# A change to a kernel

A Trainium2 kernel in raw Bass. Each change is traced through the code before it is run; then its result is given, and at the end why.

## The inputs

From the reference program:

~~~python
kernel_name = 'mk_xattn_ffn_d1_seqx_r4_87dd29'
~~~

The reference program's inputs, by name, type and shape:

~~~text
x: float32 [4, 512, 512]
ctx_1024: float32 [4, 512, 256]
L0_xattn_in_proj_w: float32 [512, 256]
L0_xattn_conv_w: float32 [512, 4]
L0_xattn_conv_b: float32 [512]
L0_xattn_x_proj_w: float32 [48, 512]
L0_xattn_dt_proj_w: float32 [512, 16]
L0_xattn_dt_proj_b: float32 [512]
L0_xattn_A_log: float32 [512, 16]
L0_xattn_D: float32 [512]
L0_ffn_w_gate: float32 [2048, 512]
L0_ffn_w_up: float32 [2048, 512]
L0_ffn_w_down: float32 [512, 2048]
L0_ffn_ln_weight: float32 [2048]
~~~

## The kernel

This version passes the check below. Parts that the changes do not touch are left out, as marked.

~~~python
from contextlib import ExitStack
import concourse.bass as bass
from concourse import mybir
F32 = mybir.dt.float32
BF16 = mybir.dt.bfloat16
ALU = mybir.AluOpType
ACT = mybir.ActivationFunctionType
AX = mybir.AxisListType
P = 128
NB, L, E = 4, 512, 512
DM, DS, DR, TAPS = 256, 16, 16, 4
KE = E // P
KL = L // P
KM = DM // P
INNER = 2048
KI = INNER // P
NJ = INNER // 512
TILES = NB * KL
B_AT, C_AT, XD = 32, 48, 64
LN_EPS, Q_EPS, RMS_EPS = 1e-5, 1e-5, 1e-6
MAGIC = 1.5 * 2.0 ** 23
WELEMS = float(INNER * E)
class Steps:
    def __init__(self, eng, sem, started):
        self.eng, self.sem, self.started, self.base, self.n = eng, sem, started, 0, 0
    def done(self, ins):
        ins.then_inc(self.sem, 1)
        self.n += 1
    def wait(self):
        value = self.base + self.n
        value = value if isinstance(value, int) else self.eng.compute_val(value)
        self.eng.wait_ge(self.started, 1)
        self.eng.wait_ge(self.sem, value)
    def enter(self, i, each):
        self.start, self.base, self.n, self.each = self.base + self.n, self.base + self.n + i * each, 0, each
    def leave(self, times):
        assert self.n == self.each, f"{self.n} steps in the loop's body"
        self.base, self.n = self.start + times * self.each, 0
def mixer_ffn(nc, x, ctx_t, in_t, conv_w, conv_b, xp_t, dt_t, dt_b, a_log, d_skip, w_all, ln_w, out):
    es = ExitStack()
    with es:
        def sb(name, shape, dt=F32):
            return es.enter_context(nc.sbuf_tensor(name, shape, dt))
        def sem(name):
            return es.enter_context(nc.semaphore(name))
        arena = sb("arena", [P, 200 * 256])
        def part(at, kib):
            return arena[:, at * 256:(at + kib) * 256]
        delta_u = part(0, 64).rearrange("p (b w k l) -> p b w k l", b=NB, w=2, k=KE)
        turned = part(64, 32).rearrange("p (b k e) -> p b k e", b=NB, k=KL)
        ctx = part(96, 16).rearrange("p (k n) -> p k n", k=KM)
        xp_s = part(112, 1).rearrange("p (k n) -> p k n", k=KE)
        in_s = part(113, 4).rearrange("p (k n) -> p k n", k=KM)
# ... lines 54 to 64 stand in the diff
        hs = part(128, 16).rearrange("p (s k l) -> p s k l", s=2, k=KE)
        ps_ = part(144, 16).rearrange("p (s k l) -> p s k l", s=2, k=KE)
        c_bc = part(160, 4).rearrange("p (s l) -> p s l", s=2)
        wg = part(0, 16).bitcast(BF16).rearrange("p (k n) -> p k n", k=4)
        wu = part(16, 16).bitcast(BF16).rearrange("p (k n) -> p k n", k=4)
        wd = part(32, 16).bitcast(BF16).rearrange("p (k n) -> p k n", k=KI)
        q1T = part(48, 16).bitcast(BF16).rearrange("p (b k n) -> p b k n", b=NB, k=KE)
        xt = part(96, 8).rearrange("p (k n) -> p k n", k=4)
        zh = part(104, 8).rearrange("p (k n) -> p k n", k=4)
        tt = part(112, 8).rearrange("p (k n) -> p k n", k=4)
# ... lines 75 to 84 left out
        ident = sb("ident", [P, P])
        identb = sb("identb", [P, P], BF16)
        ones = sb("ones", [P, P])
        diag_d = sb("diag_d", [P, KE, P])
        bT = sb("bT", [P, NB, KL, DS])
        a_neg = sb("a_neg", [P, KE, DS])
        cw = sb("cw", [P, KE, TAPS])
        cb = sb("cb", [P, KE])
# ... lines 93 to 99 stand in the diff
        mv = sb("mv", [P, 4, 2])
        var_e, rstd, scl, bia, am4, s4 = [sb(n, [P, 4]) for n in ("var_e", "rstd", "scl", "bia", "am4", "s4")]
        gsc, usc, ssq, amax, msq, rms, crm, mx, aq, dsc = [
            sb(n, [P, TILES]) for n in ("gsc", "usc", "ssq", "amax", "msq", "rms", "crm", "mx", "aq", "dsc")]
        ps = es.enter_context(nc.psum_tensor("ps", [P, 8, 512], F32))
        ps_q = ps[:, 6:8, :].rearrange("p a n -> p (a n)").bitcast(BF16).rearrange("p (k n) -> p k n", k=KI)
# ... lines 106 to 114 stand in the diff
            g_psum u_psum sg_ready h_ready ssq_ready p2_ready msq_ready rms_ready aq_ready tq_ready q_ready
            qT_psum qT_ready down_psum fin_done dve_steps act_steps pool_steps""".split()
# ... lines 117 to 123 stand in the diff
            eng.wait_ge(S["started"], 1)
            for name, v in zip(waits[0::2], values):
                eng.wait_ge(S[name] if isinstance(name, str) else name, v)
        block = es.enter_context(nc.Block())
        @block.sync
# ... lines 129 to 136 stand in the diff
                load(dsk[:], d_skip.rearrange("(k p) -> p k", p=P), "consts_loaded")
            load(a_neg[:], a_log.rearrange("(k p) n -> p k n", p=P), "consts_loaded")
            sp.wait_ge(S["started"], 1)
            xp_v = xp_t.rearrange("(k p) n -> p k n", p=P)
            load(xp_s[:, :, 0:DR], xp_v[:, :, 0:DR], "consts_loaded")
            load(xp_s[:, :, B_AT:XD], xp_v[:, :, DR:DR + 2 * DS], "consts_loaded")
            load(dt_s[0:DR, :], dt_t, "consts_loaded")
            load(dt_s[DR:DR + 1, :], dt_b.rearrange("(a n) -> a n", a=1), "consts_loaded")
# ... lines 145 to 163 stand in the diff
                        sp.wait_ge(S["p_ready"], b * (2 * DS) + j * 4 + 2 * s + 6)
                        sp.dma_start(c_bc[:, s, :], c_dram[b, j * 2 + s, :].partition_broadcast(P)
                                     ).then_inc(c_loaded[s], 16)
            def load_w(dst, first, s):
                load(dst, wq_dram[first:first + 4, :, :].rearrange("k p n -> p k n"), s)
            load_c(0)
            load_c(1)
            sp.wait_ge(S["y_kept"], 1)
            load_w(part(0, 16).bitcast(BF16).rearrange("p (k n) -> p k n", k=4), 0, "wg_loaded")
            load_c(2)
            sp.wait_ge(S["y_kept"], 2)
            load_w(part(16, 16).bitcast(BF16).rearrange("p (k n) -> p k n", k=4), 4, "wu_loaded")
            load_c(3)
            sp.wait_ge(S["y_kept"], 3)
            load_w(part(32, 16).bitcast(BF16).rearrange("p (k n) -> p k n", k=4), 8, "wd_loaded")
            sp.wait_ge(S["y_kept"], 4)
            x_v = x.rearrange("b (k p) n -> p b k n", p=P)
            out_v = out.rearrange("b (k p) n -> p (b k) n", p=P)
            def load_x(b):
                load(xt, x_v[:, b, :, :], "x_loaded")
            def store_out(t, s):
                sp.wait_ge(S["fin_done"], t + 2)
                sp.dma_start(out_v[:, t, :], o_s[:, s, :]).then_inc(out_stored[s], 16)
            load_x(0)
            with sp.Fori(0, NB - 1) as b:
                sp.wait_ge(S["x1_ready"], b + 1)
# ... lines 190 to 193 left out
                store_out(t, t % 2)
            for s in range(2):
                sp.wait_ge(out_stored[s], 16 * (TILES // 2) + 16)
        @block.gpsimd
# ... lines 198 to 206 stand in the diff
            own.done(nc.gpsimd.memset(ident[:], 0.0))
            own.wait()
# ... lines 209 to 238 stand in the diff
                        k = b * DS + j * 2 + s
                        pool.wait_ge(c_loaded[s], (b * (DS // 2) + j + 1) * 16)
                        hold(pool, "y_added", k + 1)
                        for half in range(2):
                            hold(pool, "scan_done", k * 4 + 2 * half + 2 + PRIME)
                            nc.gpsimd.tensor_tensor(
                                ps_[:, s, 2 * half:2 * half + 2, :], hs[:, s, 2 * half:2 * half + 2, :],
                                c_bc[:, s:s + 1, :].to_broadcast([P, 2, L]), ALU.mult).then_inc(S["p_ready"], 1)
            def power(i, dst, src):
                nc.gpsimd.tensor_tensor(dst, src, mhalf[:, 0:src.shape[1]], ALU.pow).then_inc(S["rstd_ready"], 1)
# ... lines 249 to 255 stand in the diff
                power(1, rstd[:], var_e[:])
            def tile(t, s, chain):
                if chain:
                    hold(pool, "msq_ready", t)
                    nc.gpsimd.tensor_tensor(rms[:, bass.ds(t - 1, 1)], msq[:, bass.ds(t - 1, 1)], mhalf[:, 0:1],
                                            ALU.pow).then_inc(S["rms_ready"], 1)
                if s is not None:
                    hold(pool, "h_ready", t * 4 + 6, "q_ready", t + 1)
                    nc.gpsimd.tensor_tensor(p2[:, s, :], h2[:, s, :], lnw, ALU.mult).then_inc(S["p2_ready"], 1)
            hold(pool, "lnw_loaded", 16)
# ... lines 266 to 269 left out
            with pool.Fori(0, NB - 1) as b:
# ... lines 271 to 276 left out
            tile(14, 0, True)
            tile(15, 1, True)
            tile(16, None, True)
        @block.scalar
# ... lines 281 to 298 stand in the diff
                hold(act, "xT_psum", b + 1)
# ... lines 300 to 322 stand in the diff
                        k = b * DS + j * 2 + s
                        hold(act, "dBu_ready", k * 4 + 4)
                        for i in range(KL):
                            nc.scalar.activation(dB[:, s, i, :], turned[:, b, i, :], ACT.Copy,
                                                 scale=bT[:, b, i, bass.ds(j * 2 + s, 1)]).then_inc(S["dB_ready"], 1)
                        for i in range(KE):
                            hold(act, "scan_done", k * 4 + i + 1)
                            nc.scalar.activation(dA[:, s, i, :], delta_u[:, b, 0, i, :], ACT.Exp,
                                                 scale=a_neg[:, i, bass.ds(j * 2 + s, 1)]).then_inc(S["dA_ready"], 1)
# ... lines 332 to 341 stand in the diff
                    nc.scalar.activation(zh[:, i, :], turned[:, b, i, :], ACT.Identity, bias=bia[:, i:i + 1],
                                         scale=rstd[:, i:i + 1]).then_inc(S["xn_ready"], 1)
            def keep_q1(b):
                hold(act, "q1T_psum", b + 1)
                nc.scalar.activation(q1T[:, b, :, :], ps_q.rearrange("p k n -> p (k n)").rearrange(
                    "p (k n) -> p k n", k=KE), ACT.Copy).then_inc(S["q1T_ready"], 1)
            def tile(t, s, chain, turn):
                for j in range(NJ):
                    if s is not None:
                        hold(act, "g_psum", t * 4 + j + 1,
                             "h_ready", t * 4 + j + 1)
                        nc.scalar.activation(sg[:, j % 2, :], ps[:, j % 2, :], ACT.Silu,
                                             scale=gsc[:, bass.ds(t, 1)]).then_inc(S["sg_ready"], 1)
                    if j == 1 and turn is not None:
                        hold(act, "qT_psum", t - 1)
                        nc.scalar.activation(q2T[:, turn, :, :], ps_q, ACT.Copy).then_inc(S["qT_ready"], 1)
                    if j == 3 and chain is not None:
                        hold(act, "aq_ready", t)
                        nc.scalar.activation(p2[:, chain, :], p2[:, chain, :], ACT.Identity, bias=magic[:],
                                             scale=aq[:, bass.ds(t - 1, 1)]).then_inc(S["tq_ready"], 1)
                if s is not None:
                    hold(act, "h_ready", t * 4 + 6)
                    nc.scalar.activation(sq_out, h2[:, s, :], ACT.Square,
                                         accum_out=ssq[:, bass.ds(t, 1)]).then_inc(S["ssq_ready"], 1)
            gate(0)
            norm2(0)
            keep_q1(0)
# ... lines 369 to 375 stand in the diff
                tile(b * 4 + 3, 1, 0, 1)
# ... lines 377 to 383 stand in the diff
            tile(17, None, None, 1)
        @block.vector
        def _(dve):
            own = Steps(dve, S["dve_steps"], S["started"])
            def step(ins):
                own.done(ins)
# ... lines 390 to 395 stand in the diff
            nc.vector.memset(xp_s, 0.0).then_inc(S["started"], 1)
            step(nc.vector.memset(ones[:], 1.0))
# ... lines 398 to 459 stand in the diff
                for i in range(KE):
                    dve.wait_ge(S["dA_ready"], k * 4 + i + 1)
                    dve.wait_ge(S["dBu_ready"], k * 4 + i + 1 + PRIME)
                    nc.vector.tensor_tensor_scan(out=hs[:, s, i, :], data0=dA[:, s, i, :], data1=ps[:, 4 + i, :],
                                                 initial=0.0, op0=ALU.mult, op1=ALU.add).then_inc(S["scan_done"], 1)
            def keep_y(b):
                dve.wait_ge(S["y_added"], b * DS + DS + 2)
                nc.vector.tensor_copy(turned[:, b, :, :], ps[:, 0:4, :]).then_inc(S["y_kept"], 1)
            scan(0, 0, 0)
            scan(0, 0, 1)
            with dve.Fori(1, DS // 2) as j:
                for s in range(2):
                    scan(0, j, s)
            with dve.Fori(1, NB) as b:
# ... lines 474 to 476 left out
                with dve.Fori(1, DS // 2) as j:
                    for s in range(2):
                        scan(b, j, s)
            keep_y(NB - 1)
            def stats(src):
                for i in range(4):
                    own.done(nc.vector.bn_stats(bst[:, i, :], src[:, i, :]))
                own.wait()
                for i in range(4):
                    own.done(nc.vector.bn_aggr(mv[:, i, :], bst[:, i, :]))
                own.wait()
                nc.vector.tensor_scalar(var_e[:], mv[:, :, 1], LN_EPS, None, ALU.add).then_inc(S["var_ready"], 1)
            def gate(b):
# ... lines 490 to 502 stand in the diff
                hold(dve, "x1_ready", b + 1)
                stats(turned[:, b, :, :])
                dve.wait_ge(S["rstd_ready"], b * 2 + 2)
                nc.vector.scalar_tensor_tensor(out=bia[:], in0=mv[:, :, 0], scalar=-1.0, in1=rstd[:], op0=ALU.mult,
                                               op1=ALU.mult).then_inc(S["bias2_ready"], 1)
                dve.wait_ge(S["xn_ready"], b * 4 + 4)
                step(nc.vector.tensor_reduce(out=am4[:], in_=zh, axis=AX.X, op=ALU.max, apply_absolute_value=True))
                step(nc.vector.tensor_scalar(am4[:], am4[:], Q_EPS, None, ALU.max))
                step(nc.vector.reciprocal(s4[:], am4[:]))
                step(nc.vector.tensor_scalar(s4[:], s4[:], 127.0, None, ALU.mult))
                step(nc.vector.tensor_scalar(gsc[:, bass.ds(b * 4, 4)], am4[:], 1.0 / 127.0, wmean[:, 0:1], ALU.mult,
                                             ALU.mult))
                step(nc.vector.tensor_scalar(usc[:, bass.ds(b * 4, 4)], am4[:], 1.0 / 127.0, wmean[:, 1:2], ALU.mult,
                                             ALU.mult))
                for i in range(4):
                    own.done(nc.vector.tensor_scalar(tt[:, i, :], zh[:, i, :], s4[:, i:i + 1], MAGIC, ALU.mult,
                                                     ALU.add))
                own.wait()
                nc.vector.tensor_scalar(q1, tt, MAGIC, 127.0, ALU.subtract, ALU.min).then_inc(S["q1_ready"], 1)
            def tile(t, s, chain, last):
                one, two = bass.ds(t - 1, 1), bass.ds(t - 2, 1)
                for j in range(NJ):
                    if s is not None:
                        dve.wait_ge(S["sg_ready"], t * 4 + j + 1)
                        dve.wait_ge(S["u_psum"], t * 4 + j + 1)
                        nc.vector.tensor_tensor(h2[:, s, j * 512:(j + 1) * 512], sg[:, j % 2, :], ps[:, 2 + j % 2, :],
                                                ALU.mult).then_inc(S["h_ready"], 1)
                    if chain is not None and j == 0:
                        dve.wait_ge(S["ssq_ready"], t)
                        step(nc.vector.tensor_scalar(msq[:, one], ssq[:, one], usc[:, one], 1.0 / INNER, ALU.mult,
                                                     ALU.mult))
                        nc.vector.tensor_scalar(msq[:, one], msq[:, one], usc[:, one], RMS_EPS, ALU.mult,
                                                ALU.add).then_inc(S["msq_ready"], 1)
                    if chain is not None and j == 1:
                        dve.wait_ge(S["p2_ready"], t)
                        step(nc.vector.tensor_reduce(out=amax[:, one], in_=p2[:, chain, :], axis=AX.X, op=ALU.max,
                                                     apply_absolute_value=True))
                    if chain is not None and j == 2:
                        dve.wait_ge(S["rms_ready"], t)
                        step(nc.vector.tensor_tensor(crm[:, one], rms[:, one], usc[:, one], ALU.mult))
                        step(nc.vector.tensor_scalar(mx[:, one], amax[:, one], crm[:, one], Q_EPS, ALU.mult, ALU.max))
                        step(nc.vector.reciprocal(aq[:, one], mx[:, one]))
                        nc.vector.tensor_scalar(aq[:, one], aq[:, one], crm[:, one], 127.0, ALU.mult,
                                                ALU.mult).then_inc(S["aq_ready"], 1)
                        step(nc.vector.tensor_scalar(dsc[:, one], mx[:, one], 1.0 / 127.0, wmean[:, 2:3], ALU.mult,
                                                     ALU.mult))
                    if last is not None and j == 3:
                        dve.wait_ge(S["down_psum"], t - 1)
                        dve.wait_ge(out_stored[last], ((t - 2) // 2) * 16 + 16 if isinstance(t, int)
                                    else (t - 2 - last) * 8 + 16)
                        nc.vector.scalar_tensor_tensor(
                            out=o_s[:, last, :], in0=ps[:, 4, :], scalar=dsc[:, two],
                            in1=part(64, 32)[:, bass.ds((t - 2) * 512, 512)], op0=ALU.mult,
                            op1=ALU.add).then_inc(S["fin_done"], 1)
                    if chain is not None and j == 3:
                        dve.wait_ge(S["tq_ready"], t)
                        nc.vector.tensor_scalar(q2[:, chain, :], p2[:, chain, :], MAGIC, 127.0, ALU.subtract,
                                                ALU.min).then_inc(S["q_ready"], 1)
            gate(0)
            norm2(0)
# ... lines 563 to 569 stand in the diff
                tile(b * 4 + 3, 1, 0, 1)
                tile(b * 4 + 4, 0, 1, 0)
                tile(b * 4 + 5, 1, 0, 1)
            own.leave(NB - 1)
            tile(14, 0, 1, 0)
            tile(15, 1, 0, 1)
            tile(16, None, 1, 0)
            tile(17, None, None, 1)
        @block.tensor
        def _(pe):
# ... lines 580 to 600 stand in the diff
                last.then_inc(S["xdbl_psum"], 1)
                hold(pe, "xdbl_ready", b + 1)
                for k in range(KL):
                    last = nc.tensor.transpose(ps[:, 5, k * XD:(k + 1) * XD], xdbl[0:XD, k * P:(k + 1) * P],
# ... lines 605 to 631 stand in the diff
                for c in range(KL):
                    last = nc.tensor.transpose(ps[:, 4 + i, c * P:(c + 1) * P], dB[:, s, c, i * P:(i + 1) * P],
                                               ident[:])
                last.then_inc(S["dBu_ready"], 1)
            def add(k, s, i, stop):
                pe.wait_ge(S["p_ready"], k * 2 + i // 2 + 1 + PRIME)
                last = mm(ps[:, i, :], ident[:], ps_[:, s, i, :], start=False, stop=stop)
                if i == KE - 1:
                    last.then_inc(S["y_added"], 1)
            def batch(b, first, last_batch):
                if not first:
                    pe.wait_ge(S["y_kept"], b)
                for i in range(KE):
                    mm(ps[:, i, :], diag_d[:, i, :], delta_u[:, b, 1, i, :], start=True, stop=False)
                with pe.Fori(0, DS // 2 - 1) as j:
                    for s in range(2):
                        for i in range(KE):
                            turn(b * DS + j * 2 + s + 2, s, i)
                            add(b * DS + j * 2 + s, s, i, False)
                for s in range(2):
                    for i in range(KE):
                        if not last_batch:
                            turn(b * DS + DS + s, s, i)
                        add(b * DS + DS - 2 + s, s, i, s == 1)
            for s in range(2):
                for i in range(KE):
                    turn(s, s, i)
            batch(0, True, False)
            with pe.Fori(1, NB - 1) as b:
                batch(b, False, False)
            batch(NB - 1, False, True)
            def gate(b):
                pe.wait_ge(S["yg_ready"], b + 1)
                for i in range(KL):
                    for k in range(KE):
                        last = nc.tensor.transpose(ps[:, 4 + i, k * P:(k + 1) * P], yg[:, k, i * P:(i + 1) * P],
                                                   ident[:])
                last.then_inc(S["yT_psum"], 1)
            def turn_q1(b):
                pe.wait_ge(S["q1_ready"], b + 1)
                q1_ps = ps_q.rearrange("p k n -> p (k n)").rearrange("p (k n) -> p k n", k=KE)
                for k in range(KE):
                    for i in range(KL):
                        last = nc.tensor.transpose(q1_ps[:, k, i * P:(i + 1) * P], q1[:, i, k * P:(k + 1) * P],
                                                   identb[:])
                last.then_inc(S["q1T_psum"], 1)
            def tile(t, b, i, s, down, gated=None):
                for j in range(NJ):
                    if s is not None:
                        pe.wait_ge(S["h_ready"], t * 4 + j + 1)
                        for bank, w, done in ((j % 2, wg, "g_psum"), (2 + j % 2, wu, "u_psum")):
                            for c in range(KE):
                                last = mm(ps[:, bank, :], q1T[:, b, c, i * P:(i + 1) * P],
                                          w[:, c, j * 512:(j + 1) * 512], start=(c == 0), stop=(c == KE - 1))
                            last.then_inc(S[done], 1)
                    if j == 0 and down is not None:
# ... lines 688 to 690 left out
                        for c in range(KI):
                            last = nc.tensor.transpose(ps_q[:, c, :], q2[:, down, c * P:(c + 1) * P], identb[:])
                        last.then_inc(S["qT_psum"], 1)
                    if j == 2 and down is not None:
                        pe.wait_ge(S["qT_ready"], t - 1)
                        pe.wait_ge(S["fin_done"], t - 1)
                        for c in range(KI):
                            last = mm(ps[:, 4, :], q2T[:, down, c, :], wd[:, c, :], start=(c == 0),
                                      stop=(c == KI - 1))
                        last.then_inc(S["down_psum"], 1)
            pe.wait_ge(S["y_kept"], NB)
# ... lines 702 to 708 left out
            with pe.Fori(0, NB - 1) as b:
# ... lines 710 to 748 left out
~~~

## The check

Each version is built for the chip and then run in the instruction-level simulator with its race detector on. The run must end, and the outputs must be finite and agree with the reference within bounds. A version can fail by a data race, a semaphore race, a deadlock, NaN or inf, wrong values, a read of memory that it has not written, or a refusal by the build. The simulator fills memory that was never written with NaN and refuses most reads of bytes that still belong to an earlier tile.

## Change 1, to the kernel above

~~~diff
--- before.py
+++ after.py
@@ -54,11 +54,12 @@
         dt_s = part(117, 2)
         xdbl = part(144, 2)
         dt_lo = part(146, 2)
-        th_s = part(120, 8)
+        corr_s = part(120, 8)
         e_s = part(128, 8)
         w_s = part(136, 8)
         du_s = part(152, 8).rearrange("p (k l) -> p k l", k=KE)
-        wq_stage = part(160, 8).bitcast(BF16).rearrange("p (s n) -> p s n", s=2)
+        w_junk = part(148, 4).bitcast(BF16)
+        wq_stage = part(96, 16).bitcast(BF16).rearrange("p (k n) -> p k n", k=4)
         wt = part(168, 32).rearrange("p (k n) -> p k n", k=4)
         dA = part(96, 16).rearrange("p (s k l) -> p s k l", s=2, k=KE)
         dB = part(112, 16).rearrange("p (s k e) -> p s k e", s=2, k=KL)
@@ -93,7 +94,7 @@
         dsk = sb("dsk", [P, KE])
         magic = sb("magic", [P, 1])
         mhalf = sb("mhalf", [P, 4])
-        wstat = sb("wstat", [P, 3])
+        wstat = sb("wstat", [P, 3 * 4])
         wmean = sb("wmean", [P, 3])
         winv = sb("winv", [P, 3])
         bst = sb("bst", [P, 4, 6])
@@ -106,9 +107,9 @@
         c_dram = nc.dram_tensor("c_rows", [NB, DS, L], F32).ap()
         wq_dram = nc.dram_tensor("w_ternary", [12, P, INNER], BF16).ap()
         names = """consts_loaded ctx_loaded started consts_set act_consts dve_consts
-            in_proj_done tap0_done conv_steps tanh_done u_ready xdbl_psum xdbl_ready dt_lo_ready xT_psum bT_ready
+            in_proj_done tap0_done conv_steps u_ready xdbl_psum xdbl_ready dt_lo_ready xT_psum bT_ready
             v_psum exp_ready w_ready ln_ready corr_ready sum_ready delta_ready du_ready duT_psum duT_ready c_stored
-            w_loaded w_summed w_total w_mean_done w_scaled w_clamped w_staged
+            w_summed w_summed_act w_total w_mean_done w_inv_ready w_scaled w_cut w_staged a_ready
             dA_ready dB_ready dBu_ready scan_done p_ready y_added y_kept
             lnw_loaded wg_loaded wu_loaded wd_loaded x_loaded var_ready rstd_ready zh_ready zt_ready sz_ready yg_ready
             yT_psum x1_ready xn_ready q1_ready q1T_psum q1T_ready bias_ready bias2_ready
@@ -117,7 +118,8 @@
         S = {n: sem(n) for n in names}
         c_loaded = [sem("c_loaded0"), sem("c_loaded1")]
         out_stored = [sem("out_stored0"), sem("out_stored1")]
-        wq_stored = [sem("wq_stored0"), sem("wq_stored1")]
+        w_loaded = [sem(f"w_loaded{k}") for k in range(4)]
+        wq_stored = [sem(f"wq_stored{k}") for k in range(4)]
         PRIME = 8
         def hold(eng, *waits):
             values = [v if isinstance(v, int) else eng.compute_val(v) for v in waits[1::2]]
@@ -129,8 +131,8 @@
         def _(sp):
             def load(dst, src, s):
                 sp.dma_start(dst, src).then_inc(S[s], 16)
+            load(in_s, in_t.rearrange("(k p) n -> p k n", p=P), "ctx_loaded")
             load(ctx, ctx_t.rearrange("(k p) n -> p k n", p=P), "ctx_loaded")
-            load(in_s, in_t.rearrange("(k p) n -> p k n", p=P), "ctx_loaded")
             load(cw[:], conv_w.rearrange("(k p) n -> p k n", p=P), "consts_loaded")
             with nc.allow_non_contiguous_dma("one column for each channel"):
                 load(cb[:], conv_b.rearrange("(k p) -> p k", p=P), "consts_loaded")
@@ -145,19 +147,27 @@
             def store_c(b):
                 sp.wait_ge(S["xdbl_ready"], b + 1)
                 sp.dma_start(c_dram[b, :, :], xdbl[C_AT:XD, :]).then_inc(S["c_stored"], 16)
-            with sp.Fori(0, 3) as w:
-                hold(sp, "w_staged", w * 4 + 1)
-                load(wt, w_all[bass.ds(w * 4, 4), :, :].rearrange("k p n -> p k n"), "w_loaded")
-                store_c(w)
+            def load_weight(w):
                 for k in range(4):
-                    hold(sp, "w_staged", w * 4 + k + 2)
-                    sp.dma_start(wq_dram[w * 4 + k, :, :], wq_stage[:, k % 2, :]).then_inc(wq_stored[k % 2], 16)
+                    sp.dma_start(wt[:, k, :], w_all[w * 4 + k, :, :]).then_inc(w_loaded[k], 16)
+            load_weight(0)
+            def store_weight(w, more):
+                for k in range(4):
+                    if more:
+                        hold(sp, "w_cut", w * 4 + k + 5)
+                        sp.dma_start(wt[:, k, :], w_all[w * 4 + k + 4, :, :]).then_inc(w_loaded[k], 16)
+                    hold(sp, "w_staged", w * 4 + k + 1)
+                    sp.dma_start(wq_dram[w * 4 + k, :, :], wq_stage[:, k, :]).then_inc(wq_stored[k], 16)
+            store_c(0)
+            with sp.Fori(0, 2) as w:
+                store_c(w + 1)
+                store_weight(w, True)
             store_c(3)
-            sp.wait_ge(S["w_staged"], 13)
+            store_weight(2, False)
             load(lnw, ln_w.partition_broadcast(P), "lnw_loaded")
             sp.wait_ge(S["c_stored"], 16 * 5)
-            for s in range(2):
-                sp.wait_ge(wq_stored[s], 16 * 6 + 16)
+            for s in range(4):
+                sp.wait_ge(wq_stored[s], 16 * 3 + 16)
             def load_c(b):
                 with sp.Fori(0, DS // 2) as j:
                     for s in range(2):
@@ -198,9 +208,8 @@
         def _(pool):
             own = Steps(pool, S["pool_steps"], S["started"])
             pool.sem_inc(S["p_ready"], PRIME)
-            pool.sem_inc(S["w_staged"], 1)
-            pool.sem_inc(wq_stored[0], 16)
-            pool.sem_inc(wq_stored[1], 16)
+            for k in range(4):
+                pool.sem_inc(wq_stored[k], 16)
             pool.sem_inc(S["c_stored"], 16)
             pool.sem_inc(out_stored[0], 16)
             pool.sem_inc(out_stored[1], 16)
@@ -209,30 +218,23 @@
             nc.gpsimd.affine_select(out=ident[:], in_=ident[:], compare_op=ALU.not_equal, fill=1.0, base=0,
                                     pattern=[[-1, P]], channel_multiplier=1).then_inc(S["consts_set"], 1)
             nc.gpsimd.memset(mhalf[:], -0.5).then_inc(S["consts_set"], 1)
-            def prepare(b):
+            def one_plus_e(b):
                 hold(pool, "exp_ready", b + 1)
                 nc.gpsimd.tensor_scalar(w_s, e_s, 1.0, 1.0, ALU.mult, ALU.add).then_inc(S["w_ready"], 1)
+            def delta_du(b):
                 hold(pool, "sum_ready", b + 1)
                 nc.gpsimd.tensor_tensor(delta_u[:, b, 0, :, :].rearrange("p k l -> p (k l)"),
-                                        delta_u[:, b, 0, :, :].rearrange("p k l -> p (k l)"), e_s,
+                                        delta_u[:, b, 0, :, :].rearrange("p k l -> p (k l)"), corr_s,
                                         ALU.subtract).then_inc(S["delta_ready"], 1)
-                hold(pool, "delta_ready", b + 1)
+                hold(pool, "delta_ready", b + 1,
+                     "duT_psum", b + 1)
                 nc.gpsimd.tensor_tensor(du_s, delta_u[:, b, 0, :, :], delta_u[:, b, 1, :, :],
                                         ALU.mult).then_inc(S["du_ready"], 1)
-            def weights(w):
-                hold(pool, "w_scaled", w + 1)
-                for k in range(4):
-                    nc.gpsimd.tensor_scalar(wt[:, k, :], wt[:, k, :], MAGIC + 1.0, MAGIC - 1.0, ALU.min,
-                                            ALU.max).then_inc(S["w_clamped"], 1)
-                for k in range(4):
-                    hold(pool, "w_clamped", w * 4 + k + 1,
-                         wq_stored[k % 2], w * 32 + k // 2 * 16 + 16)
-                    nc.gpsimd.tensor_scalar(wq_stage[:, k % 2, :], wt[:, k, :], -MAGIC, 1.0, ALU.add,
-                                            ALU.mult).then_inc(S["w_staged"], 1)
+            one_plus_e(0)
             with pool.Fori(0, NB - 1) as b:
-                prepare(b)
-                weights(b)
-            prepare(NB - 1)
+                delta_du(b)
+                one_plus_e(b + 1)
+            delta_du(NB - 1)
             with pool.Fori(0, NB) as b:
                 with pool.Fori(0, DS // 2) as j:
                     for s in range(2):
@@ -249,7 +251,7 @@
             def gate(b):
                 hold(pool, "var_ready", b * 2 + 1)
                 power(0, rstd[:], var_e[:])
-                hold(pool, "sz_ready", b + 1)
+                hold(pool, "sz_ready", b * 4 + 4)
                 nc.gpsimd.tensor_tensor(yg, turned[:, b, :, :], tt, ALU.mult).then_inc(S["yg_ready"], 1)
             def norm2(b):
                 hold(pool, "var_ready", b * 2 + 2)
@@ -281,18 +283,30 @@
         def _(act):
             own = Steps(act, S["act_steps"], S["started"])
             act.sem_inc(S["duT_ready"], 1)
-            hold(act, "consts_loaded", 16 * 8)
+            act.sem_inc(S["w_summed_act"], 1)
+            act.wait_ge(S["consts_loaded"], 16 * 8)
+            def conv(p):
+                for g in range(2):
+                    b = p * 2 + g
+                    for k in range(KE):
+                        hold(act, "in_proj_done", b * KE + k + 1)
+                        nc.scalar.activation(delta_u[:, b, 1, k, :], ps[:, 4 * g + k, :], ACT.Identity,
+                                             bias=cb[:, k:k + 1],
+                                             scale=cw[:, k, TAPS - 1:TAPS]).then_inc(S["tap0_done"], 1)
+                for g in range(2):
+                    b = p * 2 + g
+                    hold(act, "conv_steps", (b + 3) * (KE * 3))
+                    u = delta_u[:, b, 1, :, :].rearrange("p k l -> p (k l)")
+                    nc.scalar.activation(u, u, ACT.Silu).then_inc(S["u_ready"], 1)
+            with act.Fori(0, NB // 2) as p:
+                conv(p)
             nc.scalar.activation(a_neg[:], a_neg[:], ACT.Exp).then_inc(S["act_consts"], 1)
-            hold(act, "dve_consts", 1)
-            def conv(b):
-                for k in range(KE):
-                    hold(act, "in_proj_done", b * KE + k + 1)
-                    nc.scalar.activation(delta_u[:, b, 1, k, :], ps[:, k, :], ACT.Identity, bias=cb[:, k:k + 1],
-                                         scale=cw[:, k, TAPS - 1:TAPS]).then_inc(S["tap0_done"], 1)
-                hold(act, "conv_steps", (b + 1) * (KE * 3))
-                nc.scalar.activation(th_s, delta_u[:, b, 1, :, :].rearrange("p k l -> p (k l)"),
-                                     ACT.Tanh).then_inc(S["tanh_done"], 1)
-            def prepare(b):
+            def sum_weight(w):
+                for k in (2, 3):
+                    hold(act, w_loaded[k], w * 16 + 16, "w_summed_act", w * 2 + k - 1)
+                    nc.scalar.activation(w_junk, wt[:, k, :], ACT.Abs,
+                                         accum_out=wstat[:, bass.ds(w * 4 + k, 1)]).then_inc(S["w_summed_act"], 1)
+            def softplus(b):
                 hold(act, "xdbl_psum", b + 1,
                      "c_stored", b * 16 + 16)
                 nc.scalar.activation(xdbl[0:XD, :], ps[0:XD, 4, :], ACT.Copy).then_inc(S["xdbl_ready"], 1)
@@ -300,23 +314,43 @@
                 nc.scalar.activation(bT[:, b, :, :],
                                      ps[:, 5, 0:KL * XD].rearrange("p (k n) -> p k n", k=KL)[:, :, B_AT:C_AT],
                                      ACT.Copy).then_inc(S["bT_ready"], 1)
-                hold(act, "v_psum", b + 1)
-                v = ps[:, 4:8, :].rearrange("p k l -> p (k l)")
+                hold(act, "v_psum", b + 1, "corr_ready", b + 1)
+                v = ps[:, 0:4, :].rearrange("p k l -> p (k l)")
                 own.done(nc.scalar.activation(e_s, v, ACT.Abs))
                 own.wait()
                 nc.scalar.activation(e_s, e_s, ACT.Exp, scale=-1.0).then_inc(S["exp_ready"], 1)
+            def log(b):
                 hold(act, "w_ready", b + 1)
                 nc.scalar.activation(delta_u[:, b, 0, :, :].rearrange("p k l -> p (k l)"), w_s,
                                      ACT.Ln).then_inc(S["ln_ready"], 1)
-                hold(act, "duT_psum", b + 1)
+            def scale_weight(w, chunks):
+                for k in chunks:
+                    hold(act, "w_inv_ready", w + 1)
+                    nc.scalar.activation(wt[:, k, :], wt[:, k, :], ACT.Identity, bias=magic[:],
+                                         scale=winv[:, bass.ds(w, 1)]).then_inc(S["w_scaled"], 1)
+            def keep_duT(b):
+                hold(act, "duT_psum", b + 2)
                 nc.scalar.activation(turned[:, b, :, :], ps[:, 4:8, :], ACT.Copy).then_inc(S["duT_ready"], 1)
-            conv(0)
-            with act.Fori(0, NB - 1) as b:
+            def prepare(b, more):
+                softplus(b + 1)
+                scale_weight(b, (0, 1))
+                log(b + 1)
+                scale_weight(b, (2, 3))
+                keep_duT(b)
+                if more:
+                    sum_weight(b + 1)
+            sum_weight(0)
+            softplus(0)
+            log(0)
+            with act.Fori(0, NB - 2) as b:
                 own.enter(b, 1)
-                conv(b + 1)
-                prepare(b)
-            own.leave(NB - 1)
-            prepare(NB - 1)
+                prepare(b, True)
+            own.leave(NB - 2)
+            prepare(NB - 2, False)
+            keep_duT(NB - 1)
+            act.wait_ge(S["a_ready"], 1)
+            for k in range(4):
+                act.wait_ge(wq_stored[k], 64)
             with act.Fori(0, NB) as b:
                 with act.Fori(0, DS // 2) as j:
                     for s in range(2):
@@ -332,10 +366,8 @@
             def gate(b):
                 hold(act, "bias_ready", b + 1)
                 for i in range(4):
-                    own.done(nc.scalar.activation(zh[:, i, :], xt[:, i, :], ACT.Identity, bias=bia[:, i:i + 1],
-                                                  scale=scl[:, i:i + 1]))
-                own.wait()
-                nc.scalar.activation(tt, zh, ACT.Tanh).then_inc(S["zt_ready"], 1)
+                    nc.scalar.activation(tt[:, i, :], xt[:, i, :], ACT.Silu, bias=bia[:, i:i + 1],
+                                         scale=rstd[:, i:i + 1]).then_inc(S["sz_ready"], 1)
             def norm2(b):
                 hold(act, "bias2_ready", b + 1)
                 for i in range(4):
@@ -369,7 +401,6 @@
             tile(0, 0, None, None)
             tile(1, 1, 0, None)
             with act.Fori(0, NB - 1) as b:
-                own.enter(b, 4)
                 gate(b + 1)
                 tile(b * 4 + 2, 0, 1, 0)
                 norm2(b + 1)
@@ -377,7 +408,6 @@
                 keep_q1(b + 1)
                 tile(b * 4 + 4, 0, 1, 0)
                 tile(b * 4 + 5, 1, 0, 1)
-            own.leave(NB - 1)
             tile(14, 0, 1, 0)
             tile(15, 1, 0, 1)
             tile(16, None, 1, 0)
@@ -390,6 +420,10 @@
                 own.wait()
             dve.sem_inc(S["scan_done"], PRIME)
             dve.sem_inc(S["w_mean_done"], 1)
+            dve.sem_inc(S["w_cut"], 4)
+            dve.sem_inc(S["sum_ready"], 1)
+            dve.sem_inc(S["corr_ready"], 1)
+            dve.sem_inc(S["conv_steps"], 2 * KE * 3)
             dve.sem_inc(S["h_ready"], 2)
             dve.sem_inc(S["q_ready"], 2)
             dve.sem_inc(S["fin_done"], 1)
@@ -398,62 +432,72 @@
             step(nc.vector.memset(magic[:], MAGIC))
             step(nc.vector.memset(dt_lo[0:32, :], 1.0))
             dve.wait_ge(S["consts_loaded"], 16 * 8)
-            step(nc.vector.tensor_scalar(cw[:], cw[:], 0.5, None, ALU.mult))
-            step(nc.vector.tensor_scalar(cb[:], cb[:], 0.5, None, ALU.mult))
-            dve.wait_ge(S["act_consts"], 1)
-            step(nc.vector.tensor_scalar(a_neg[:], a_neg[:], -1.0, None, ALU.mult))
             dve.wait_ge(S["consts_set"], 2)
             step(nc.vector.tensor_copy(identb[:], ident[:]))
             for k in range(KE):
                 own.done(nc.vector.tensor_scalar(diag_d[:, k, :], ident[:], dsk[:, k:k + 1], None, ALU.mult))
             own.wait()
             nc.vector.memset(wstat[:], 0.0).then_inc(S["dve_consts"], 1)
-            def conv(b):
+            def conv(b, g):
                 v = delta_u[:, b, 1, :, :]
                 for i in range(1, TAPS):
                     for k in range(KE):
                         if i == 1:
                             dve.wait_ge(S["tap0_done"], b * KE + k + 1)
                         else:
-                            dve.wait_ge(S["conv_steps"], b * (KE * 3) + (i - 2) * KE + k + 1)
+                            dve.wait_ge(S["conv_steps"], (b + 2) * (KE * 3) + (i - 2) * KE + k + 1)
                         nc.vector.scalar_tensor_tensor(
-                            out=v[:, k, i:], in0=ps[:, k, 0:L - i], scalar=cw[:, k, TAPS - 1 - i:TAPS - i],
+                            out=v[:, k, i:], in0=ps[:, 4 * g + k, 0:L - i], scalar=cw[:, k, TAPS - 1 - i:TAPS - i],
                             in1=v[:, k, i:], op0=ALU.mult, op1=ALU.add).then_inc(S["conv_steps"], 1)
-                dve.wait_ge(S["tanh_done"], b + 1)
-                vf = v.rearrange("p k l -> p (k l)")
-                nc.vector.scalar_tensor_tensor(out=vf, in0=th_s, scalar=1.0, in1=vf, op0=ALU.add,
-                                               op1=ALU.mult).then_inc(S["u_ready"], 1)
-            def prepare(b):
+            def softplus(b):
                 dve.wait_ge(S["xdbl_ready"], b + 1)
                 nc.vector.tensor_copy(dt_lo[0:DR, :], xdbl[0:DR, :]).then_inc(S["dt_lo_ready"], 1)
                 dve.wait_ge(S["w_ready"], b + 1)
-                nc.vector.scalar_tensor_tensor(out=e_s, in0=w_s, scalar=1.0, in1=e_s, op0=ALU.subtract,
+                if not (isinstance(b, int) and b == 0):
+                    dve.wait_ge(S["delta_ready"], b)
+                nc.vector.scalar_tensor_tensor(out=corr_s, in0=w_s, scalar=1.0, in1=e_s, op0=ALU.subtract,
                                                op1=ALU.subtract).then_inc(S["corr_ready"], 1)
                 dve.wait_ge(S["ln_ready"], b + 1)
                 d = delta_u[:, b, 0, :, :].rearrange("p k l -> p (k l)")
-                nc.vector.scalar_tensor_tensor(out=d, in0=ps[:, 4:8, :].rearrange("p k l -> p (k l)"), scalar=0.0,
+                nc.vector.scalar_tensor_tensor(out=d, in0=ps[:, 0:4, :].rearrange("p k l -> p (k l)"), scalar=0.0,
                                                in1=d, op0=ALU.max, op1=ALU.add).then_inc(S["sum_ready"], 1)
-            def weights(w):
-                dve.wait_ge(S["w_loaded"], w * 16 + 16)
-                wf = wt.rearrange("p k n -> p (k n)")
-                nc.vector.tensor_reduce(out=wstat[:, bass.ds(w, 1)], in_=wf, axis=AX.X, op=ALU.add,
-                                        apply_absolute_value=True).then_inc(S["w_summed"], 1)
+            def sum_weight(w):
+                for k in (0, 1):
+                    dve.wait_ge(w_loaded[k], w * 16 + 16)
+                    nc.vector.tensor_reduce(out=wstat[:, bass.ds(w * 4 + k, 1)], in_=wt[:, k, :], axis=AX.X,
+                                            op=ALU.add, apply_absolute_value=True).then_inc(S["w_summed"], 1)
+            def mean_weight(w):
                 dve.wait_ge(S["w_total"], w + 1)
                 m = wmean[:, bass.ds(w, 1)]
-                nc.vector.tensor_scalar(m, ps[:, 0, 0:1], 1.0 / WELEMS, Q_EPS, ALU.mult,
+                nc.vector.tensor_scalar(m, ps[:, 6, 0:1], 1.0 / WELEMS, Q_EPS, ALU.mult,
                                         ALU.max).then_inc(S["w_mean_done"], 1)
                 dve.wait_ge(S["w_mean_done"], w + 2)
-                step(nc.vector.reciprocal(winv[:, bass.ds(w, 1)], m))
-                nc.vector.tensor_scalar(wf, wf, winv[:, bass.ds(w, 1)], MAGIC, ALU.mult,
-                                        ALU.add).then_inc(S["w_scaled"], 1)
-            conv(0)
-            with dve.Fori(0, NB - 1) as b:
-                own.enter(b, 1)
-                conv(b + 1)
-                prepare(b)
-                weights(b)
-            own.leave(NB - 1)
-            prepare(NB - 1)
+                nc.vector.reciprocal(winv[:, bass.ds(w, 1)], m).then_inc(S["w_inv_ready"], 1)
+            def cut_weight(w):
+                for k in range(4):
+                    dve.wait_ge(S["w_scaled"], w * 4 + k + 1)
+                    dve.wait_ge(wq_stored[k], w * 16 + 16)
+                    nc.vector.tensor_scalar(wq_stage[:, k, :], wt[:, k, :], MAGIC, 1.0, ALU.subtract,
+                                            ALU.min).then_inc(S["w_cut"], 1)
+                    dve.wait_ge(S["w_cut"], w * 4 + k + 5)
+                    nc.vector.tensor_scalar(wq_stage[:, k, :], wq_stage[:, k, :], -1.0, None,
+                                            ALU.max).then_inc(S["w_staged"], 1)
+            def prepare(b, more):
+                mean_weight(b)
+                softplus(b + 1)
+                cut_weight(b)
+                if more:
+                    sum_weight(b + 1)
+            with dve.Fori(0, NB // 2) as p:
+                for g in range(2):
+                    conv(p * 2 + g, g)
+            sum_weight(0)
+            dve.wait_ge(S["act_consts"], 1)
+            nc.vector.tensor_scalar(a_neg[:], a_neg[:], -1.0, None, ALU.mult).then_inc(S["a_ready"], 1)
+            softplus(0)
+            with dve.Fori(0, NB - 2) as b:
+                prepare(b, True)
+            prepare(NB - 2, False)
             def scan(b, j, s):
                 k = b * DS + j * 2 + s
                 dve.wait_ge(S["p_ready"], k * 2 + 6)
@@ -490,13 +534,8 @@
                 hold(dve, "x_loaded", b * 16 + 16)
                 stats(xt)
                 dve.wait_ge(S["rstd_ready"], b * 2 + 1)
-                step(nc.vector.tensor_scalar(scl[:], rstd[:], 0.5, None, ALU.mult))
-                nc.vector.scalar_tensor_tensor(out=bia[:], in0=mv[:, :, 0], scalar=-1.0, in1=scl[:], op0=ALU.mult,
+                nc.vector.scalar_tensor_tensor(out=bia[:], in0=mv[:, :, 0], scalar=-1.0, in1=rstd[:], op0=ALU.mult,
                                                op1=ALU.mult).then_inc(S["bias_ready"], 1)
-                dve.wait_ge(S["zt_ready"], b + 1)
-                ttf, zf = tt.rearrange("p k n -> p (k n)"), zh.rearrange("p k n -> p (k n)")
-                nc.vector.scalar_tensor_tensor(out=ttf, in0=ttf, scalar=1.0, in1=zf, op0=ALU.add,
-                                               op1=ALU.mult).then_inc(S["sz_ready"], 1)
             def norm2(b):
                 dve.wait_ge(S["yT_psum"], b + 1)
                 nc.vector.tensor_tensor(turned[:, b, :, :], ps[:, 4:8, :], xt, ALU.add).then_inc(S["x1_ready"], 1)
@@ -563,7 +602,7 @@
             tile(0, 0, None, None)
             tile(1, 1, 0, None)
             with dve.Fori(0, NB - 1) as b:
-                own.enter(b, 9 + 4 * 5 + 10 + 4 + 4 * 2)
+                own.enter(b, 8 + 4 * 5 + 10 + 4 + 4 * 2)
                 gate(b + 1)
                 tile(b * 4 + 2, 0, 1, 0)
                 norm2(b + 1)
@@ -580,21 +619,18 @@
             mm = nc.tensor.matmul
             pe.sem_inc(S["dBu_ready"], PRIME)
             pe.sem_inc(S["y_added"], 2)
+            pe.sem_inc(S["duT_psum"], 1)
             pe.wait_ge(S["ctx_loaded"], 32)
-            pe.wait_ge(S["dve_consts"], 1)
-            pe.wait_ge(S["consts_loaded"], 16 * 8)
-            def conv(b, first):
-                if not first:
-                    pe.wait_ge(S["conv_steps"], b * (KE * 3))
-                    pe.wait_ge(S["w_mean_done"], b)
+            def conv(b, g):
+                pe.wait_ge(S["conv_steps"], (b + 1) * (KE * 3))
                 for k in range(KE):
                     for c in range(KM):
-                        last = mm(ps[:, k, :], in_s[:, c, k * P:(k + 1) * P], ctx[:, c, bass.ds(b * L, L)],
+                        last = mm(ps[:, 4 * g + k, :], in_s[:, c, k * P:(k + 1) * P], ctx[:, c, bass.ds(b * L, L)],
                                   start=(c == 0), stop=(c == KM - 1))
                     last.then_inc(S["in_proj_done"], 1)
-            def prepare(b):
+            def project(b):
                 pe.wait_ge(S["u_ready"], b + 1)
-                pe.wait_ge(S["duT_ready"], b + 1)
+                pe.wait_ge(S["duT_ready"], b + 1 if isinstance(b, int) and b == 0 else b)
                 for k in range(KE):
                     last = mm(ps[0:XD, 4, :], xp_s[:, k, :], delta_u[:, b, 1, k, :], start=(k == 0),
                               stop=(k == KE - 1))
@@ -605,27 +641,37 @@
                                                ident[0:XD, 0:XD])
                 last.then_inc(S["xT_psum"], 1)
                 pe.wait_ge(S["dt_lo_ready"], b + 1)
-                pe.wait_ge(S["bT_ready"], b + 1)
+                pe.wait_ge(S["sum_ready"], b + 1)
                 for k in range(KE):
-                    last = mm(ps[:, 4 + k, :], dt_s[0:DR + 1, k * P:(k + 1) * P], dt_lo[0:DR + 1, :], start=True,
+                    last = mm(ps[:, k, :], dt_s[0:DR + 1, k * P:(k + 1) * P], dt_lo[0:DR + 1, :], start=True,
                               stop=True)
                 last.then_inc(S["v_psum"], 1)
+            def turn_du(b):
                 pe.wait_ge(S["du_ready"], b + 1)
                 for i in range(KL):
                     for k in range(KE):
                         last = nc.tensor.transpose(ps[:, 4 + i, k * P:(k + 1) * P], du_s[:, k, i * P:(i + 1) * P],
                                                    ident[:])
                 last.then_inc(S["duT_psum"], 1)
-            def weights(w):
-                pe.wait_ge(S["w_summed"], w + 1)
-                pe.wait_ge(S["conv_steps"], (w + 2) * (KE * 3))
-                mm(ps[:, 0, 0:1], ones[:], wstat[:, bass.ds(w, 1)], start=True, stop=True).then_inc(S["w_total"], 1)
-            conv(0, True)
+            with pe.Fori(0, NB // 2) as p:
+                for g in range(2):
+                    conv(p * 2 + g, g)
+            pe.wait_ge(S["dve_consts"], 1)
+            pe.wait_ge(S["consts_loaded"], 16 * 8)
+            pe.wait_ge(S["conv_steps"], (NB + 2) * (KE * 3))
+            project(0)
             with pe.Fori(0, NB - 1) as b:
-                conv(b + 1, False)
-                prepare(b)
-                weights(b)
-            prepare(NB - 1)
+                project(b + 1)
+                pe.wait_ge(S["bT_ready"], b + 2)
+                pe.wait_ge(S["w_summed"], b * 2 + 2)
+                pe.wait_ge(S["w_summed_act"], b * 2 + 3)
+                for k in range(4):
+                    last = mm(ps[:, 6, 0:1], ones[:], wstat[:, bass.ds(b * 4 + k, 1)], start=(k == 0), stop=(k == 3))
+                last.then_inc(S["w_total"], 1)
+                pe.wait_ge(S["w_mean_done"], b + 2)
+                turn_du(b)
+            pe.wait_ge(S["duT_ready"], NB)
+            turn_du(NB - 1)
             def turn(k, s, i):
                 pe.wait_ge(S["dB_ready"], k * 4 + 4)
                 pe.wait_ge(S["scan_done"], k * 4 + i + 1 + PRIME - 4)
~~~

### Trace

1. Hunks in order.
- Arena: `corr_s` at 120-128 KiB replaces `th_s`; `w_junk` at 148-152; `wq_stage` moves to 96-112, four slots.
- `wstat` grows to 12 columns. Semaphores: `w_loaded[4]`, `wq_stored[4]`, `w_summed_act`, `w_inv_ready`, `w_cut` and `a_ready` arrive.
- SP: per-chunk weight loads and stores, and `store_c` reordered.
- Pool: weight work removed; `one_plus_e` and `delta_du` split; the subtract reads `corr_s`; gate waits on `sz_ready` at b*4+4.
- ACT: conv in pairs with Silu, `sum_weight`, `softplus`, `log`, `scale_weight`, `keep_duT`, and a gate with Silu.
- DVE: new initial increments on `w_cut` (4), `sum_ready` (1), `corr_ready` (1), `conv_steps` (24); conv, softplus and weight functions rewritten; gate shortened.
- PE: `duT_psum` starts at 1; conv uses banks 0-3 or 4-7; v moves to banks 0-3; the total moves to bank 6; `turn_du` trails by one batch.

2. Arena overlaps. `wq_stage` takes the bytes of `ctx`. The first `cut_weight` write follows `w_scaled`, which needs `winv`, then `w_total`, which PE issues after all conv matmuls. `ctx` is dead by then. `w_junk` 148-152 lies between `dt_lo` (146-148) and `du_s` (152-160). `corr_s` 120-128 lies above `dt_s` (117-119). `dB` (112-128) reuses `corr_s` only after the prepare phase, behind `duT_psum`. No overlap bites.

3. The conv counter starts at 24. Silu of b waits `(b + 3) * (KE * 3)`: b=0 gives 36 = 24+12, the twelve steps of batch 0; b=3 gives 72 = 24+48. PE conv of b waits (b+1)*12: 12 and 24 pass at once for b=0,1; b=2 needs 36, batch 0 finished on banks 0-3; b=3 needs 48, batch 1 finished. DVE's inner wait at i=2, k=0 is (b+2)*12+1, the first step of that batch. Every user of this counter carries the offset.

4. Weights. `w_cut` starts at 4. DVE waits w*4+k+5 after its own cut, and SP waits the same before reloading chunk k, so `wt[:, k, :]` has been read. `wq_stored[k]` starts at 16; w=0 waits 16, w=1 waits 32, w=2 waits 48, and the final value is 64, as SP and ACT wait. `w_loaded[k]` is one semaphore per slot, so successive DMAs do not share a partial count: the reload needs the earlier chunk cut. `w_summed_act` starts at 1; ACT waits w*2+1 and w*2+2, and PE waits b*2+3. That orders the shared `w_junk` too.

5. `corr_ready` starts at 1. ACT's softplus(b) waits `"corr_ready", b + 1`: for b=0 that is the initial 1; for b=1 it is 2, the correction of batch 0 finished reading `e_s`. The intent is "the previous batch", and it holds. The same chain keeps `w_s` from being overwritten, since `one_plus_e(b+1)` waits `exp_ready`.

6. `sum_ready` starts at 1 as well, by `dve.sem_inc(S["sum_ready"], 1)`. The real increment of batch b takes it to b+2. PE's project(b) waits `S["sum_ready"], b + 1`, the previous batch's sum, before it rewrites banks 0-3: right. Pool's `delta_du(b)` keeps `hold(pool, "sum_ready", b + 1)`. Does Pool need batch b or b-1? It reads `delta_u[:, b, 0]` and `corr_s`, both made for batch b. It needs b+2.
 For b=0 the value 1 is there from DVE's first instructions. Pool issues `one_plus_e(0)` (behind `exp_ready` 1), then the subtract at once. Meanwhile ACT's `log(0)` waits only `w_ready` 1 and writes `delta_u[:, 0, 0]`; DVE writes `corr_s` after `w_ready` 1, then adds the max into `delta_u[:, 0, 0]` after `ln_ready` 1.

7. Does another wait order Pool behind those writers? Between `one_plus_e(0)` and the subtract stands only that hold. `delta_ready` and `duT_psum` (initial 1) come after the subtract. DVE's softplus(0) skips its `delta_ready` wait, and nothing in it waits for Pool's subtract. So Pool reads `corr_s` and reads and writes `delta_u[:, 0, 0]` unordered against ACT's Ln and DVE's two writes. The Trainium skill says engines run independently and synchronise only through semaphores.
 Middle trip, b=1: Pool waits 2, reached by batch 0's sum; before it, `one_plus_e(1)` waited `exp_ready` 2. Ln(1), corr(1) and sum(1) may all still be pending. b=3 waits 4, which sum(2) gives. Each batch is exposed.

8. Consequences. At the first trip `corr_s` and `delta_u[:, 0, 0]` have no earlier writer in the printed lines, so the early subtract may also read memory that was never written. Any subtraction result can be overwritten by Ln, and du may be formed from the wrong delta. These follow from the same missing order.

9. PE's banks 4-7. project(1) waits `duT_ready` 1 and turn_du(0) follows it; keep_duT(0) waits `duT_psum` 2 and gives `duT_ready` 2; project(2) waits 2. turn_du(3) waits `duT_ready` 4, given by keep_duT(2). The bank 6 total is read before `w_mean_done` b+2, and turn_du comes after that. Pool's `du_s` rewrite waits `duT_psum` b+1: b=1 needs 2, turn_du(0) done. Closed.

10. Deadlock check. project(1) needs u_ready 2, `xdbl_ready` 2 and `sum_ready` 2; ACT softplus(1) needs `c_stored` 32, given by store_c(0) over the initial 16. DVE's mean_weight(0) waits `w_total`, which PE issues after project(1), yet project(1) waits on `dt_lo_ready` 2 from DVE softplus(1), which is queued after mean_weight(0). Is this a cycle? `dt_lo_ready` 2 is incremented by `softplus(b + 1)`, and `prepare` on DVE runs `mean_weight(b)` first, waiting `w_total` 1. PE reaches the total only after `project(b + 1)`, where `pe.wait_ge(S["dt_lo_ready"], b + 1)` with argument 1 asks for 2. PE waits for DVE, and DVE waits for PE: a true cycle.

11. Checking step 10 against the order of the lines. PE's loop body begins `project(b + 1)`, and the `w_total` matmuls follow it. DVE's softplus(0) supplied only `dt_lo_ready` 1, and no `sem_inc` on `dt_lo_ready` or `w_total` is printed. The cycle stands on every schedule. It is reached only after batch 0's softplus and Pool's subtract of batch 0, which step 6 shows racing earlier in the run.

12. Weighing. The Pool subtract of batch 0 is met first, unordered against Ln and the DVE writes whatever the timing. The hang between project(1) and mean_weight(0) is certain too, but comes later, once both queues have passed batch 0. A read of memory never written is a face of the first fault. The forecast is a data race on `delta_u` and `corr_s`, with deadlock the next likely report.

Verdict before the run: it fails with a data race (chance of passing: 2 in 100).

### Result

The version failed with a data race.

~~~text
RaceCondition: Single-core race (core 0)
WRITE(arena) without proper synchronization with prior op READ(arena) which is Pool instruction #10, but this WRITE is only synchronized with Pool instructions through #9.
Prior Instruction I-406 :  PL TensorTensor out=[dt.float32@arena_set:R[Pool_tmp_411][[51200, 128], [1, 2048]]] in=[dt.float32@arena_set:R[Pool_tmp_411][[51200, 128], [1, 2048]], dt.float32@arena_set+30720:[[51200, 128], [1, 2048]]] op=AluOpType.subtract  update:S[delta_ready]++1
Current Instruction I-1833 : DVE TensorScalarPtr wait:S[w_ready]>=1 out=[dt.float32@arena_set+30720:[[51200, 128], [1, 2048]]] in=[dt.float32@arena_set+34816:[[51200, 128], [1, 2048]], 1, dt.float32@arena_set+32768:[[51200, 128], [1, 2048]]] op0=AluOpType.subtract reverse0=False op1=AluOpType.subtract reverse1=False apply_transpose=False is_tensor_scalar_addr=False is_scalar_tensor_tensor=True is_tensor_tensor_scan=False negate_second_output=False  update:S[corr_ready]++1
~~~

## Trying a fix

Step 6 found it: Pool instruction #10, I-406, is the subtract reading `corr_s` (element 30720); DVE's I-1833, waiting `w_ready` 1, writes it. Pool needs `sum_ready` b + 2. Steps 10 and 11 hold too: `w_total` must precede `project(b + 1)`.

~~~diff
--- before.py
+++ after.py
@@ -223,5 +223,5 @@
                 nc.gpsimd.tensor_scalar(w_s, e_s, 1.0, 1.0, ALU.mult, ALU.add).then_inc(S["w_ready"], 1)
             def delta_du(b):
-                hold(pool, "sum_ready", b + 1)
+                hold(pool, "sum_ready", b + 2)
                 nc.gpsimd.tensor_tensor(delta_u[:, b, 0, :, :].rearrange("p k l -> p (k l)"),
                                         delta_u[:, b, 0, :, :].rearrange("p k l -> p (k l)"), corr_s,
@@ -662,6 +662,4 @@
             project(0)
             with pe.Fori(0, NB - 1) as b:
-                project(b + 1)
-                pe.wait_ge(S["bT_ready"], b + 2)
                 pe.wait_ge(S["w_summed"], b * 2 + 2)
                 pe.wait_ge(S["w_summed_act"], b * 2 + 3)
@@ -669,4 +667,6 @@
                     last = mm(ps[:, 6, 0:1], ones[:], wstat[:, bass.ds(b * 4 + k, 1)], start=(k == 0), stop=(k == 3))
                 last.then_inc(S["w_total"], 1)
+                project(b + 1)
+                pe.wait_ge(S["bT_ready"], b + 2)
                 pe.wait_ge(S["w_mean_done"], b + 2)
                 turn_du(b)
~~~

Count b + 2 puts batch b's correction, Ln and sum before Pool's subtract. Issuing the total first frees `mean_weight(b)`, then `softplus(b + 1)`. The total now writes bank 6 earlier: `w_summed_act` b * 2 + 3 comes after `keep_duT(b - 1)` on ACT, so that read is over. `bT_ready` and `w_mean_done` still precede `turn_du(b)`. The other counts balance; left-out lines and a fault still hidden remain the risk. Chance of passing: 85 in 100.

The patched version passed the check.

The run confirms both edits together; neither was tested alone, and the patched version was not run on a chip. The patch cures the Pool race and by the printed lines removes the cycle. It gives up letting `project(b + 1)` run ahead of the weight sums of trip b. "`w_total` must precede `project(b + 1)`" is too strong: copying `dt_lo` before `mean_weight(b)` on DVE would also break the cycle.

## Why change 1 failed

Before the change `sum_ready` had no initial increment, so `b + 1` was batch b's own sum, and both PE and DVE ran `prepare(b)` before `weights(b)`. The rule comes from the code; the Trainium skill ("Trainium Architecture — The Big Picture") says that engines run in parallel and synchronise only through semaphores. A chip would be harmed: Pool could subtract stale or half-written data, and by the printed lines the cycle would hang the kernel (not run).

The trace in hindsight. The forecast of a data race was right. Step 6 decided it, by finding that Pool needs b+2; step 7 found no other wait.

Step 11, which the try says holds, finds the cycle rightly but is false in "reached only after batch 0's softplus and Pool's subtract of batch 0". Nothing in the cycle waits for that subtract: `mean_weight(0)` follows DVE's `softplus(0)`, and `project(1)` needs no `delta_ready`.

The later trips in step 7 could not occur in this version, since `exp_ready` 2 needs `v_psum` 2 from the blocked `project(1)`.

The first run settles the `corr_s` race. No run showed the cycle of step 10, but the printed lines carry it.

To carry over. When a semaphore gains an initial increment, recount every wait on it, and ask whether each waiter needs the previous trip's event or this trip's. When a stage is moved behind a wait for another engine's event, check that the other engine does not need that stage before it gives the event.
